# A change to a kernel

A Trainium2 kernel in Tile for eight cores. Each change is traced through the code before it is run; then its result is given, and at the end why.

## The inputs

From the reference program:

~~~python
kernel_name = 'mk_adj_resnorm_d4_adj_r2_63b20f'
~~~

The reference program's inputs, by name, type and shape, before any split over the cores:

~~~text
x: bfloat16 [64, 128, 128]
adj: bfloat16 [64, 128, 128]
L0_gnn_W: bfloat16 [128, 256]
L0_gnn_b: bfloat16 [128]
L1_gnn_W: bfloat16 [128, 128]
L1_gnn_a: bfloat16 [256]
L2_gnn_weight: bfloat16 [128, 128]
L2_gnn_bias: bfloat16 [128]
L3_gnn_W1: bfloat16 [256, 128]
L3_gnn_b1: bfloat16 [128]
L3_gnn_W2: bfloat16 [128, 128]
L3_gnn_b2: bfloat16 [128]
L3_gnn_gamma: bfloat16 [128]
L3_gnn_beta: bfloat16 [128]
~~~

## The kernel

This version passes the check below.

~~~python
from concourse import mybir, bass
from concourse.masks import make_identity
BF = mybir.dt.bfloat16
F32 = mybir.dt.float32
AF = mybir.ActivationFunctionType
ALU = mybir.AluOpType
X = mybir.AxisListType.X
NB = 8
NSTEP = 17
EPS = 1e-5
def input_shard_spec():
    s = ("core_a", "core_b", "hbm")
    return {"x": (s, None, None), "adj": (s, None, None)}
def kernel(tc, ins, outs):
    nc = tc.nc
    V, S, G, T = nc.vector, nc.scalar, nc.gpsimd, nc.tensor
    out = outs[0]
    from contextlib import ExitStack
    with ExitStack() as es:
        cp = es.enter_context(tc.tile_pool(name="const", bufs=1))
        wp = es.enter_context(tc.tile_pool(name="work", bufs=3))
        kp = es.enter_context(tc.tile_pool(name="keep", bufs=5))
        bp = es.enter_context(tc.tile_pool(name="big", bufs=3))
        mp = es.enter_context(tc.tile_pool(name="mt", bufs=4))
        dp = es.enter_context(tc.tile_pool(name="dram", bufs=5, space=bass.MemoryType.DRAM))
        yp = es.enter_context(tc.tile_pool(name="yps", bufs=2, space=bass.MemoryType.PSUM))
        ap = es.enter_context(tc.tile_pool(name="aps", bufs=2, space=bass.MemoryType.PSUM))
        pp = es.enter_context(tc.tile_pool(name="pps", bufs=2, space=bass.MemoryType.PSUM))
        def psum(shape, dt=F32):
            return pp.tile(shape, dt, name="pre", tag="pre")
        S.preload_act_table_set("natural_log_exp_and_others")
        xs = cp.tile([128, NB, 128], BF, name="xs")
        adj = cp.tile([128, NB, 128], BF, name="adj")
        nc.sync.dma_start(out=xs[:, 0, :], in_=ins["x"][0])
        nc.scalar.dma_start(out=adj[:, 0, :], in_=ins["adj"][0])
        w0 = cp.tile([128, 256], BF, name="w0")
        nc.sync.dma_start(out=w0[:], in_=ins["L0_gnn_W"][:, :])
        b0r = cp.tile([1, 128], BF, name="b0r")
        nc.scalar.dma_start(out=b0r[:], in_=ins["L0_gnn_b"][:].unsqueeze(0))
        w1 = cp.tile([128, 129], BF, name="w1")
        nc.sync.dma_start(out=w1[:, 0:128], in_=ins["L1_gnn_W"][:, :])
        a_bc = cp.tile([128, 256], BF, name="a_bc")
        nc.scalar.dma_start(out=a_bc[:], in_=ins["L1_gnn_a"][:].unsqueeze(0).broadcast_to([128, 256]))
        w2 = cp.tile([128, 128], BF, name="w2")
        nc.sync.dma_start(out=w2[:], in_=ins["L2_gnn_weight"][:, :])
        b2l_bc = cp.tile([128, 128], BF, name="b2l_bc")
        nc.scalar.dma_start(out=b2l_bc[:], in_=ins["L2_gnn_bias"][:].unsqueeze(0).broadcast_to([128, 128]))
        w31 = cp.tile([128, 2, 128], BF, name="w31")
        nc.sync.dma_start(out=w31[:], in_=ins["L3_gnn_W1"][:, :].rearrange("(t h) k -> h t k", t=2))
        w32 = cp.tile([128, 128], BF, name="w32")
        nc.scalar.dma_start(out=w32[:], in_=ins["L3_gnn_W2"][:, :])
        b31r = cp.tile([1, 128], BF, name="b31r")
        nc.scalar.dma_start(out=b31r[:], in_=ins["L3_gnn_b1"][:].unsqueeze(0))
        rows = cp.tile([128, 3, 128], BF, name="rows")
        for k, nme in enumerate(["L3_gnn_b2", "L3_gnn_gamma", "L3_gnn_beta"]):
            nc.sync.dma_start(out=rows[:, k, :], in_=ins[nme][:].unsqueeze(0).broadcast_to([128, 128]))
        cols = cp.tile([128, 2], BF, name="cols")
        with nc.allow_non_contiguous_dma(reason="bias columns"):
            nc.sync.dma_start(out=cols[:, 0:1], in_=ins["L3_gnn_b1"][:].unsqueeze(1))
            nc.sync.dma_start(out=cols[:, 1:2], in_=ins["L3_gnn_b2"][:].unsqueeze(1))
        nc.sync.dma_start(out=xs[:, 1:NB, :], in_=ins["x"][1:NB].rearrange("b n d -> n b d"))
        nc.scalar.dma_start(out=adj[:, 1:NB, :], in_=ins["adj"][1:NB].rearrange("b n d -> n b d"))
        ident = cp.tile([128, 128], BF, name="ident")
        make_identity(nc, ident[:])
        ones1 = cp.tile([1, 128], BF, name="ones1")
        V.memset(ones1[:], 1.0)
        onesd = cp.tile([128, 128], BF, name="onesd")
        V.memset(onesd[:], 1.0 / 128)
        p = psum([128, 2, 128], BF)
        T.transpose(p[:, 0, :], w0[:, 0:128], ident[:])
        T.transpose(p[:, 1, :], w0[:, 128:256], ident[:])
        wab = cp.tile([128, 256], BF, name="wab")
        S.copy(wab[:], p[:].rearrange("p a b -> p (a b)"))
        tmpa = cp.tile([128, 2, 128], F32, name="tmpa")
        V.tensor_tensor(tmpa[:], w1[:, 0:128].unsqueeze(1).broadcast_to([128, 2, 128]),
                        a_bc[:].rearrange("p (t o) -> p t o", t=2), ALU.mult)
        wa = cp.tile([128, 2], F32, name="wa")
        V.reduce_sum(wa[:], tmpa[:], axis=X)
        V.tensor_copy(w1[:, 128:129], wa[:, 1:2])
        warep = cp.tile([128, 2, 128], BF, name="warep")
        V.tensor_copy(warep[:], wa[:].unsqueeze(2).broadcast_to([128, 2, 128]))
        mean2 = cp.tile([128, 2], F32, name="mean2")
        V.reduce_sum(mean2[:, 0:1], w32[:], axis=X)
        V.reduce_sum(mean2[:, 1:2], rows[:, 0, :], axis=X)
        V.tensor_scalar(mean2[:], mean2[:], 1.0 / 128, None, ALU.mult)
        w2c = cp.tile([128, 128], BF, name="w2c")
        V.tensor_scalar(w2c[:], w32[:], mean2[:, 0:1], None, ALU.subtract)
        w2g = cp.tile([128, 128], BF, name="w2g")
        V.scalar_tensor_tensor(w2g[:], w32[:], mean2[:, 0:1], rows[:, 1, :], ALU.subtract, ALU.mult)
        b2cg = cp.tile([128, 128], BF, name="b2cg")
        V.scalar_tensor_tensor(b2cg[:], rows[:, 0, :], mean2[:, 1:2], rows[:, 1, :], ALU.subtract, ALU.mult)
        b2col = cp.tile([128, 1], F32, name="b2col")
        V.tensor_scalar(b2col[:], cols[:, 1:2], mean2[:, 1:2], None, ALU.subtract)
        nb1 = cp.tile([128, 1], F32, name="nb1")
        V.tensor_scalar(nb1[:], cols[:, 0:1], -1.0, None, ALU.mult)
        p = psum([128, 128], BF)
        T.transpose(p[:], w2c[:], ident[:])
        w2cT = cp.tile([128, 128], BF, name="w2cT")
        S.copy(w2cT[:], p[:])
        epsc = cp.tile([128, 1], F32, name="epsc")
        V.memset(epsc[:], EPS)
        deg = cp.tile([128, NB], F32, name="deg")
        rdeg = cp.tile([128, NB], F32, name="rdeg")
        dis = cp.tile([128, NB], F32, name="dis")
        for sl in (slice(0, 1), slice(1, NB)):
            n = sl.stop - sl.start
            V.reduce_sum(deg[:, sl], adj[:, sl, :], axis=X)
            V.reciprocal(rdeg[:, sl], deg[:, sl])
            d1 = cp.tile([128, n], F32, name=f"d1{n}")
            G.tensor_scalar(d1[:], deg[:, sl], 1.0, None, ALU.add)
            z1 = cp.tile([128, n], F32, name=f"z1{n}")
            V.tensor_scalar(z1[:], d1[:], 0.0, None, ALU.is_equal)
            G.tensor_tensor(d1[:], d1[:], z1[:], ALU.add)
            S.activation(d1[:], d1[:], AF.Ln)
            S.activation(d1[:], d1[:], AF.Exp, scale=-0.5)
            V.tensor_scalar(z1[:], z1[:], -1.0, 1.0, ALU.mult, ALU.add)
            G.tensor_tensor(dis[:, sl], d1[:], z1[:], ALU.mult)
        mine = cp.tile([128, NB, 128], BF, name="mine")
        def layernorm(r, outap):
            st = wp.tile([128, 6], F32, name="st")
            V.bn_stats(st[:], r)
            mv = wp.tile([128, 2], F32, name="mv")
            V.bn_aggr(mv[:], st[:])
            rs = wp.tile([128, 1], F32, name="rs")
            S.activation(rs[:], mv[:, 1:2], AF.Ln, bias=epsc[:, 0:1])
            S.activation(rs[:], rs[:], AF.Exp, scale=-0.5)
            V.tensor_scalar(outap, r, mv[:, 0:1], rs[:, 0:1], ALU.subtract, ALU.mult)
        def transposed(src, name):
            p = psum([128, 128], BF)
            T.transpose(p[:], src, ident[:])
            t = wp.tile([128, 128], BF, name=name)
            S.copy(t[:], p[:])
            return t
        st_ = {}
        def prelude(b):
            x = xs[:, b, :]
            A = adj[:, b, :]
            p = psum([128, 2, 128], BF)
            T.transpose(p[:, 0, :], x, ident[:])
            T.transpose(p[:, 1, :], A, ident[:])
            xaT = kp.tile([128, 2, 128], BF, name="xaT")
            S.copy(xaT[:], p[:])
            xT, aT = xaT[:, 0, :], xaT[:, 1, :]
            yield 1
            p = psum([128, 256])
            T.matmul(p[:], xT, wab[:], start=True, stop=False)
            T.matmul(p[:, 0:128], ones1[:], b0r[:], start=False, stop=True)
            pu = wp.tile([128, 256], BF, name="pu")
            S.copy(pu[:], p[:])
            p = psum([128, 128])
            T.matmul(p[:], A, pu[:, 128:256], start=True, stop=True)
            t = wp.tile([128, 128], F32, name="t")
            V.scalar_tensor_tensor(t[:], p[:], rdeg[:, b:b + 1], pu[:, 0:128], ALU.mult, ALU.add)
            r = wp.tile([128, 128], F32, name="r")
            V.scalar_tensor_tensor(r[:], t[:], 0.0, x, ALU.max, ALU.add)
            yield 1
            x1 = wp.tile([128, 128], BF, name="x1")
            layernorm(r[:], x1[:])
            yield 1
            x1T = transposed(x1[:], "x1T")
            yield 1
            p = psum([128, 385])
            T.matmul(p[:, 0:128], warep[:, 0, :], x1T[:], start=True, stop=True)
            T.matmul(p[:, 128:256], warep[:, 1, :], x1T[:], start=True, stop=True)
            T.matmul(p[:, 256:385], x1T[:], w1[:], start=True, stop=True)
            nsm = wp.tile([128, 2], F32, name="nsm")
            V.reduce_max(nsm[:, 0:1], p[:, 128:256], axis=X)
            sm = nsm[:, 0:1]
            hx = wp.tile([128, 129], BF, name="hx")
            G.memset(hx[:, 128:129], 1.0)
            S.copy(hx[:, 0:128], p[:, 256:384])
            yield 1
            pq = wp.tile([128, 2], F32, name="pq")
            V.tensor_scalar(pq[:, 0:1], p[:, 384:385], sm, None, ALU.subtract)
            V.tensor_scalar(pq[:, 1:2], pq[:, 0:1], 0.2, None, ALU.mult)
            S.activation(pq[:], pq[:], AF.Exp)
            ab = wp.tile([128, 2, 128], F32, name="ab")
            V.tensor_scalar(ab[:, 0, :], p[:, 0:128], sm, 0.0, ALU.add, ALU.min)
            V.scalar_tensor_tensor(ab[:, 1, :], p[:, 0:128], sm, ab[:, 0, :], ALU.add, ALU.subtract)
            yield 1
            AB = wp.tile([128, 2, 128], BF, name="AB")
            S.activation(AB[:, 0, :], ab[:, 0, :], AF.Exp, scale=0.8)
            S.activation(AB[:, 1, :], ab[:, 1, :], AF.Exp, scale=-0.8)
            ET = wp.tile([128, 128], BF, name="ET")
            t1 = wp.tile([128, 128], BF, name="t1")
            V.tensor_scalar(t1[:], AB[:, 1, :], pq[:, 1:2], None, ALU.mult)
            V.scalar_tensor_tensor(ET[:], AB[:, 0, :], pq[:, 0:1], t1[:], ALU.mult, ALU.max)
            yield 1
            p = psum([128, 257])
            T.matmul(p[:, 0:128], aT, hx[:, 0:128], start=True, stop=True)
            T.matmul(p[:, 128:257], ET[:], hx[:], start=True, stop=True)
            aw = wp.tile([128, 128], F32, name="aw")
            S.copy(aw[:], p[:, 0:128])
            rd = wp.tile([128, 1], F32, name="rd")
            V.reciprocal(rd[:], p[:, 256:257])
            o = wp.tile([128, 128], F32, name="o")
            V.scalar_tensor_tensor(o[:], p[:, 128:256], rd[:, 0:1], aw[:], ALU.mult, ALU.add)
            yield 1
            r = wp.tile([128, 128], F32, name="r")
            V.scalar_tensor_tensor(r[:], o[:], 0.2, o[:], ALU.mult, ALU.max)
            r2 = wp.tile([128, 128], F32, name="r2")
            V.tensor_tensor(r2[:], r[:], x1[:], ALU.add)
            yield 1
            x2 = wp.tile([128, 128], BF, name="x2")
            layernorm(r2[:], x2[:])
            yield 1
            x2T = transposed(x2[:], "x2T")
            xb = wp.tile([128, 128], F32, name="xb")
            G.tensor_tensor(xb[:], x2[:], b2l_bc[:], ALU.add)
            yield 1
            p = psum([128, 128])
            T.matmul(p[:], x2T[:], w2[:], start=True, stop=True)
            s = wp.tile([128, 128], BF, name="s")
            S.activation(s[:], p[:], AF.Copy, scale=dis[:, b:b + 1])
            p = psum([128, 128])
            T.matmul(p[:], aT, s[:], start=True, stop=False)
            T.matmul(p[:], ident[:], s[:], start=False, stop=True)
            r = wp.tile([128, 128], F32, name="r")
            V.scalar_tensor_tensor(r[:], p[:], dis[:, b:b + 1], xb[:], ALU.mult, ALU.add)
            yield 1
            x3 = kp.tile([128, 128], BF, name="x3")
            layernorm(r[:], x3[:])
            yield 1
            x3T = transposed(x3[:], "x3T")
            yield 1
            p = psum([128, 2, 128])
            T.matmul(p[:].rearrange("p a b -> p (a b)"), x3T[:], w31[:].rearrange("p a b -> p (a b)"), start=True, stop=False)
            T.matmul(p[:, 0, :], ones1[:], b31r[:], start=False, stop=True)
            uh = kp.tile([128, 2, 128], BF, name="uh")
            S.copy(uh[:], p[:])
            ud = dp.tile([128, 128], BF, name="ud")
            nc.sync.dma_start(out=ud[:], in_=uh[:, 0, :])
            nhj = kp.tile([128, 128], BF, name="nhj")
            G.tensor_scalar(nhj[:], uh[:, 1, :], -1.0, None, ALU.mult)
            yield 1
            p = psum([128, 2, 128])
            T.matmul(p[:, 0, :], w31[:, 0, :], x3T[:], start=True, stop=True)
            T.matmul(p[:, 1, :], w31[:, 1, :], x3T[:], start=True, stop=True)
            nu = kp.tile([128, 128, 2], BF, name="nu")
            S.activation(nu[:], p[:, 0, :].unsqueeze(2).broadcast_to([128, 128, 2]), AF.Identity, scale=-1.0, bias=nb1[:, 0:1])
            hjT = kp.tile([128, 128], BF, name="hjT")
            S.copy(hjT[:], p[:, 1, :])
            yield 1
            p = psum([128, 128])
            T.matmul(p[:], w2c[:], nu[:, :, 0], start=True, stop=True)
            cT = wp.tile([128, 128], BF, name="cT")
            S.activation(cT[:], p[:], AF.Identity, scale=-1.0, bias=b2col[:, 0:1])
            c2 = kp.tile([128, 128], BF, name="c2")
            G.tensor_tensor(c2[:], cT[:], cT[:], ALU.mult)
            p = psum([128, 128])
            T.matmul(p[:], w2cT[:], cT[:], start=True, stop=True)
            g2 = kp.tile([128, 128], BF, name="g2")
            S.mul(g2[:], p[:], 2.0 / 128)
            st_[b] = dict(x3=x3, aT=aT, uh=uh, nhj=nhj, ud=ud, nu=nu, hjT=hjT, c2=c2, g2=g2)
            yield 1
        def main_chunk(b, q):
            d = st_[b]
            if q == 0:
                mf = bp.tile([128, 128, 128], BF, name="mf")
                d["mf"] = mf
                for h in range(4):
                    nc.sync.dma_start(out=mf[:, h * 32:(h + 1) * 32, :],
                                      in_=d["ud"][h * 32:(h + 1) * 32, :].unsqueeze(0).broadcast_to([128, 32, 128]))
                d["var"] = ap.tile([128, 128], F32, name="acc", tag="acc")
                T.matmul(d["var"][:], onesd[:], d["c2"][:], start=True, stop=False)
            var = d["var"]
            mT = mp.tile([128, 16, 128], BF, name="mT")
            V.tensor_tensor(
                mT[:].rearrange("p i (j t) -> p i j t", t=2),
                d["hjT"][:].rearrange("p (j t) -> p j t", t=2).unsqueeze(1).broadcast_to([128, 16, 64, 2]),
                d["nu"][:, q * 16:(q + 1) * 16, :].unsqueeze(2).broadcast_to([128, 16, 64, 2]), ALU.max)
            for hh in range(2):
                y = yp.tile([128, 8, 128], F32, name="y")
                for k in range(2):
                    T.matmul(y[:, k * 4:(k + 1) * 4, :].rearrange("p a b -> p (a b)"), w2c[:],
                             mT[:, hh * 8 + k * 4:hh * 8 + (k + 1) * 4, :].rearrange("p a b -> p (a b)"), start=True, stop=True)
                sq = mp.tile([128, 8, 128], BF, name="sq")
                S.activation(sq[:], y[:], AF.Square)
                for k in range(8):
                    i = q * 16 + hh * 8 + k
                    T.matmul(var[:, i:i + 1], mT[:, hh * 8 + k, :], d["g2"][:, i:i + 1], start=False, stop=False)
                for k in range(8):
                    i = q * 16 + hh * 8 + k
                    T.matmul(var[:, i:i + 1], sq[:, k, :], onesd[:, 0:1], start=False, stop=(i == 127))
        def main_w(b):
            d = st_[b]
            ve = wp.tile([128, 128], F32, name="ve")
            V.tensor_scalar(ve[:], d["var"][:], 0.0, None, ALU.max)
            S.activation(ve[:], ve[:], AF.Ln, bias=epsc[:, 0:1])
            S.activation(ve[:], ve[:], AF.Exp, scale=-0.5)
            w = wp.tile([128, 128], BF, name="w")
            G.tensor_tensor(w[:], ve[:], d["aT"], ALU.mult)
            d["w"] = w
        def agg_chunk(b, q):
            d = st_[b]
            w = d["w"]
            mf = d["mf"]
            sl = mf[:, q * 16:(q + 1) * 16, :]
            V.tensor_tensor(sl, sl, d["nhj"][:].unsqueeze(1).broadcast_to([128, 16, 128]), ALU.max)
            if q == 0:
                d["z"] = ap.tile([128, 128], F32, name="acc", tag="acc")
                T.matmul(d["z"][:], d["uh"][:, 1, :], w[:], start=True, stop=False)
            for k in range(16):
                i = q * 16 + k
                T.matmul(d["z"][:, i:i + 1], mf[:, i, :], w[:, i:i + 1], start=False, stop=(i == 127))
        def final(b):
            d = st_[b]
            zT = wp.tile([128, 128], BF, name="zT")
            S.copy(zT[:], d["z"][:])
            p = psum([128, 128])
            T.matmul(p[:], zT[:], w2g[:], start=True, stop=False)
            T.matmul(p[:], d["w"][:], b2cg[:], start=False, stop=False)
            T.matmul(p[:], d["aT"], rows[:, 2, :], start=False, stop=True)
            r = wp.tile([128, 128], F32, name="r")
            V.tensor_tensor(r[:], p[:], d["x3"][:], ALU.add)
            layernorm(r[:], mine[:, b, :])
        LOOK = 2
        gens = [prelude(k) for k in range(LOOK)]
        done = False
        while not done:
            done = True
            for gn in gens:
                if next(gn, None) is not None:
                    done = False
        for b in range(NB + 1):
            gen = prelude(b + LOOK) if b + LOOK < NB else iter(())
            acc = 0.0
            for q in range(8):
                if b < NB:
                    main_chunk(b, q)
                if b >= 1:
                    agg_chunk(b - 1, q)
                acc += NSTEP / 8
                while acc >= 1:
                    acc -= 1
                    next(gen, None)
            for _ in gen:
                pass
            if b < NB:
                main_w(b)
            if b >= 1:
                final(b - 1)
        every = cp.tile([128, 8, NB * 128], BF, name="every")
        with tc.collective(replica_groups=[list(range(8))], shared_outs=[every[:]], sems=1) as cc:
            (recv,) = cc.sems
            cc.remote_dma_broadcast_einops(every[:], mine[:].rearrange("p b d -> p (b d)"), remote_sem=recv, repeat="R p f -> S p R f")
            cc.wait_inc(recv, 16, acquire=[every[:]])
        for r in range(8):
            eng = nc.sync if r % 2 == 0 else nc.scalar
            eng.dma_start(out=out[r * NB:(r + 1) * NB].rearrange("b n d -> n b d"),
                          in_=every[:, r, :].rearrange("p (b d) -> p b d", d=128))
~~~

## The check

Each version is built for the chip and then run in the instruction-level simulator with its race detector on. The run must end, and the outputs must be finite and agree with the reference within bounds. A version can fail by a data race, a semaphore race, a deadlock, NaN or inf, wrong values, a read of memory that it has not written, or a refusal by the build. The simulator fills memory that was never written with NaN and refuses most reads of bytes that still belong to an earlier tile. Tile gives a tile its slot at its first write; tiles of one tag take their slots in the order in which the code first writes them, while other ready work may be reordered; a deadlock over slots is found when the kernel is built.

## Change 1, to the kernel above

~~~diff
--- before.py
+++ after.py
@@ -6,7 +6,6 @@
 ALU = mybir.AluOpType
 X = mybir.AxisListType.X
 NB = 8
-NSTEP = 17
 EPS = 1e-5
 def input_shard_spec():
     s = ("core_a", "core_b", "hbm")
@@ -24,113 +23,119 @@
         mp = es.enter_context(tc.tile_pool(name="mt", bufs=4))
         dp = es.enter_context(tc.tile_pool(name="dram", bufs=5, space=bass.MemoryType.DRAM))
         yp = es.enter_context(tc.tile_pool(name="yps", bufs=2, space=bass.MemoryType.PSUM))
-        ap = es.enter_context(tc.tile_pool(name="aps", bufs=2, space=bass.MemoryType.PSUM))
+        ap = es.enter_context(tc.tile_pool(name="aps", bufs=1, space=bass.MemoryType.PSUM))
         pp = es.enter_context(tc.tile_pool(name="pps", bufs=2, space=bass.MemoryType.PSUM))
+        E = mybir.EngineType
+        es.enter_context(tc.manual_schedule(engines={E.PE, E.Activation, E.DVE, E.Pool}))
         def psum(shape, dt=F32):
             return pp.tile(shape, dt, name="pre", tag="pre")
         S.preload_act_table_set("natural_log_exp_and_others")
         xs = cp.tile([128, NB, 128], BF, name="xs")
         adj = cp.tile([128, NB, 128], BF, name="adj")
-        nc.sync.dma_start(out=xs[:, 0, :], in_=ins["x"][0])
-        nc.scalar.dma_start(out=adj[:, 0, :], in_=ins["adj"][0])
         w0 = cp.tile([128, 256], BF, name="w0")
-        nc.sync.dma_start(out=w0[:], in_=ins["L0_gnn_W"][:, :])
         b0r = cp.tile([1, 128], BF, name="b0r")
-        nc.scalar.dma_start(out=b0r[:], in_=ins["L0_gnn_b"][:].unsqueeze(0))
         w1 = cp.tile([128, 129], BF, name="w1")
-        nc.sync.dma_start(out=w1[:, 0:128], in_=ins["L1_gnn_W"][:, :])
         a_bc = cp.tile([128, 256], BF, name="a_bc")
-        nc.scalar.dma_start(out=a_bc[:], in_=ins["L1_gnn_a"][:].unsqueeze(0).broadcast_to([128, 256]))
         w2 = cp.tile([128, 128], BF, name="w2")
-        nc.sync.dma_start(out=w2[:], in_=ins["L2_gnn_weight"][:, :])
         b2l_bc = cp.tile([128, 128], BF, name="b2l_bc")
-        nc.scalar.dma_start(out=b2l_bc[:], in_=ins["L2_gnn_bias"][:].unsqueeze(0).broadcast_to([128, 128]))
         w31 = cp.tile([128, 2, 128], BF, name="w31")
-        nc.sync.dma_start(out=w31[:], in_=ins["L3_gnn_W1"][:, :].rearrange("(t h) k -> h t k", t=2))
         w32 = cp.tile([128, 128], BF, name="w32")
-        nc.scalar.dma_start(out=w32[:], in_=ins["L3_gnn_W2"][:, :])
         b31r = cp.tile([1, 128], BF, name="b31r")
-        nc.scalar.dma_start(out=b31r[:], in_=ins["L3_gnn_b1"][:].unsqueeze(0))
         rows = cp.tile([128, 3, 128], BF, name="rows")
+        cols = cp.tile([128, 2], BF, name="cols")
+        D = nc.sync.dma_start
+        def bc(ap, n):
+            return ap.unsqueeze(0).broadcast_to([128, n])
+        S.dma_start(out=w0[:], in_=ins["L0_gnn_W"][:, :])
+        D(out=xs[:, 0:2, :], in_=ins["x"][0:2].rearrange("b n d -> n b d"))
+        D(out=adj[:, 0:2, :], in_=ins["adj"][0:2].rearrange("b n d -> n b d"))
+        D(out=b0r[:], in_=ins["L0_gnn_b"][:].unsqueeze(0))
+        D(out=w1[:, 0:128], in_=ins["L1_gnn_W"][:, :])
+        D(out=a_bc[:], in_=bc(ins["L1_gnn_a"][:], 256))
+        D(out=w2[:], in_=ins["L2_gnn_weight"][:, :])
+        D(out=b2l_bc[:], in_=bc(ins["L2_gnn_bias"][:], 128))
+        D(out=xs[:, 2:NB, :], in_=ins["x"][2:NB].rearrange("b n d -> n b d"))
+        D(out=adj[:, 2:NB, :], in_=ins["adj"][2:NB].rearrange("b n d -> n b d"))
+        D(out=w31[:], in_=ins["L3_gnn_W1"][:, :].rearrange("(t h) k -> h t k", t=2))
+        D(out=b31r[:], in_=ins["L3_gnn_b1"][:].unsqueeze(0))
+        D(out=w32[:], in_=ins["L3_gnn_W2"][:, :])
         for k, nme in enumerate(["L3_gnn_b2", "L3_gnn_gamma", "L3_gnn_beta"]):
-            nc.sync.dma_start(out=rows[:, k, :], in_=ins[nme][:].unsqueeze(0).broadcast_to([128, 128]))
-        cols = cp.tile([128, 2], BF, name="cols")
+            D(out=rows[:, k, :], in_=bc(ins[nme][:], 128))
         with nc.allow_non_contiguous_dma(reason="bias columns"):
-            nc.sync.dma_start(out=cols[:, 0:1], in_=ins["L3_gnn_b1"][:].unsqueeze(1))
-            nc.sync.dma_start(out=cols[:, 1:2], in_=ins["L3_gnn_b2"][:].unsqueeze(1))
-        nc.sync.dma_start(out=xs[:, 1:NB, :], in_=ins["x"][1:NB].rearrange("b n d -> n b d"))
-        nc.scalar.dma_start(out=adj[:, 1:NB, :], in_=ins["adj"][1:NB].rearrange("b n d -> n b d"))
+            D(out=cols[:, 0:1], in_=ins["L3_gnn_b1"][:].unsqueeze(1))
+            D(out=cols[:, 1:2], in_=ins["L3_gnn_b2"][:].unsqueeze(1))
         ident = cp.tile([128, 128], BF, name="ident")
         make_identity(nc, ident[:])
         ones1 = cp.tile([1, 128], BF, name="ones1")
         V.memset(ones1[:], 1.0)
         onesd = cp.tile([128, 128], BF, name="onesd")
         V.memset(onesd[:], 1.0 / 128)
-        p = psum([128, 2, 128], BF)
-        T.transpose(p[:, 0, :], w0[:, 0:128], ident[:])
-        T.transpose(p[:, 1, :], w0[:, 128:256], ident[:])
-        wab = cp.tile([128, 256], BF, name="wab")
-        S.copy(wab[:], p[:].rearrange("p a b -> p (a b)"))
-        tmpa = cp.tile([128, 2, 128], F32, name="tmpa")
-        V.tensor_tensor(tmpa[:], w1[:, 0:128].unsqueeze(1).broadcast_to([128, 2, 128]),
-                        a_bc[:].rearrange("p (t o) -> p t o", t=2), ALU.mult)
-        wa = cp.tile([128, 2], F32, name="wa")
-        V.reduce_sum(wa[:], tmpa[:], axis=X)
-        V.tensor_copy(w1[:, 128:129], wa[:, 1:2])
-        warep = cp.tile([128, 2, 128], BF, name="warep")
-        V.tensor_copy(warep[:], wa[:].unsqueeze(2).broadcast_to([128, 2, 128]))
-        mean2 = cp.tile([128, 2], F32, name="mean2")
-        V.reduce_sum(mean2[:, 0:1], w32[:], axis=X)
-        V.reduce_sum(mean2[:, 1:2], rows[:, 0, :], axis=X)
-        V.tensor_scalar(mean2[:], mean2[:], 1.0 / 128, None, ALU.mult)
-        w2c = cp.tile([128, 128], BF, name="w2c")
-        V.tensor_scalar(w2c[:], w32[:], mean2[:, 0:1], None, ALU.subtract)
-        w2g = cp.tile([128, 128], BF, name="w2g")
-        V.scalar_tensor_tensor(w2g[:], w32[:], mean2[:, 0:1], rows[:, 1, :], ALU.subtract, ALU.mult)
-        b2cg = cp.tile([128, 128], BF, name="b2cg")
-        V.scalar_tensor_tensor(b2cg[:], rows[:, 0, :], mean2[:, 1:2], rows[:, 1, :], ALU.subtract, ALU.mult)
-        b2col = cp.tile([128, 1], F32, name="b2col")
-        V.tensor_scalar(b2col[:], cols[:, 1:2], mean2[:, 1:2], None, ALU.subtract)
-        nb1 = cp.tile([128, 1], F32, name="nb1")
-        V.tensor_scalar(nb1[:], cols[:, 0:1], -1.0, None, ALU.mult)
-        p = psum([128, 128], BF)
-        T.transpose(p[:], w2c[:], ident[:])
-        w2cT = cp.tile([128, 128], BF, name="w2cT")
-        S.copy(w2cT[:], p[:])
         epsc = cp.tile([128, 1], F32, name="epsc")
         V.memset(epsc[:], EPS)
+        wab = cp.tile([128, 256], BF, name="wab")
+        warep = cp.tile([128, 2, 128], BF, name="warep")
+        w2c = cp.tile([128, 128], BF, name="w2c")
+        w2g = cp.tile([128, 128], BF, name="w2g")
+        b2cg = cp.tile([128, 128], BF, name="b2cg")
+        b2col = cp.tile([128, 1], F32, name="b2col")
+        nb1 = cp.tile([128, 1], F32, name="nb1")
+        w2cT = cp.tile([128, 128], BF, name="w2cT")
         deg = cp.tile([128, NB], F32, name="deg")
         rdeg = cp.tile([128, NB], F32, name="rdeg")
         dis = cp.tile([128, NB], F32, name="dis")
-        for sl in (slice(0, 1), slice(1, NB)):
+        def setup_l0():
+            p = psum([128, 2, 128], BF)
+            T.transpose(p[:, 0, :], w0[:, 0:128], ident[:])
+            T.transpose(p[:, 1, :], w0[:, 128:256], ident[:])
+            S.copy(wab[:], p[:].rearrange("p a b -> p (a b)"))
+        def setup_l1():
+            tmpa = cp.tile([128, 2, 128], F32, name="tmpa")
+            V.tensor_tensor(tmpa[:], w1[:, 0:128].unsqueeze(1).broadcast_to([128, 2, 128]),
+                            a_bc[:].rearrange("p (t o) -> p t o", t=2), ALU.mult)
+            wa = cp.tile([128, 2], F32, name="wa")
+            V.reduce_sum(wa[:], tmpa[:], axis=X)
+            V.tensor_copy(w1[:, 128:129], wa[:, 1:2])
+            V.tensor_copy(warep[:], wa[:].unsqueeze(2).broadcast_to([128, 2, 128]))
+        def setup_l3():
+            mean2 = cp.tile([128, 2], F32, name="mean2")
+            V.reduce_sum(mean2[:, 0:1], w32[:], axis=X)
+            V.reduce_sum(mean2[:, 1:2], rows[:, 0, :], axis=X)
+            V.tensor_scalar(mean2[:], mean2[:], 1.0 / 128, None, ALU.mult)
+            V.tensor_scalar(w2c[:], w32[:], mean2[:, 0:1], None, ALU.subtract)
+            V.scalar_tensor_tensor(w2g[:], w32[:], mean2[:, 0:1], rows[:, 1, :], ALU.subtract, ALU.mult)
+            V.scalar_tensor_tensor(b2cg[:], rows[:, 0, :], mean2[:, 1:2], rows[:, 1, :], ALU.subtract, ALU.mult)
+            V.tensor_scalar(b2col[:], cols[:, 1:2], mean2[:, 1:2], None, ALU.subtract)
+            V.tensor_scalar(nb1[:], cols[:, 0:1], -1.0, None, ALU.mult)
+            p = psum([128, 128], BF)
+            T.transpose(p[:], w2c[:], ident[:])
+            S.copy(w2cT[:], p[:])
+        def setup_deg(sl):
             n = sl.stop - sl.start
             V.reduce_sum(deg[:, sl], adj[:, sl, :], axis=X)
             V.reciprocal(rdeg[:, sl], deg[:, sl])
-            d1 = cp.tile([128, n], F32, name=f"d1{n}")
-            G.tensor_scalar(d1[:], deg[:, sl], 1.0, None, ALU.add)
-            z1 = cp.tile([128, n], F32, name=f"z1{n}")
+        def setup_dis():
+            d1 = cp.tile([128, NB], F32, name="d1")
+            V.tensor_scalar(d1[:], deg[:], 1.0, None, ALU.add)
+            z1 = cp.tile([128, NB], F32, name="z1")
             V.tensor_scalar(z1[:], d1[:], 0.0, None, ALU.is_equal)
-            G.tensor_tensor(d1[:], d1[:], z1[:], ALU.add)
+            V.tensor_tensor(d1[:], d1[:], z1[:], ALU.add)
             S.activation(d1[:], d1[:], AF.Ln)
             S.activation(d1[:], d1[:], AF.Exp, scale=-0.5)
             V.tensor_scalar(z1[:], z1[:], -1.0, 1.0, ALU.mult, ALU.add)
-            G.tensor_tensor(dis[:, sl], d1[:], z1[:], ALU.mult)
-        mine = cp.tile([128, NB, 128], BF, name="mine")
-        def layernorm(r, outap):
+            V.tensor_tensor(dis[:], d1[:], z1[:], ALU.mult)
+        def ln_stats(r):
             st = wp.tile([128, 6], F32, name="st")
             V.bn_stats(st[:], r)
             mv = wp.tile([128, 2], F32, name="mv")
             V.bn_aggr(mv[:], st[:])
+            return mv
+        def ln_rstd(mv):
             rs = wp.tile([128, 1], F32, name="rs")
             S.activation(rs[:], mv[:, 1:2], AF.Ln, bias=epsc[:, 0:1])
             S.activation(rs[:], rs[:], AF.Exp, scale=-0.5)
+            return rs
+        def ln_apply(outap, r, mv, rs):
             V.tensor_scalar(outap, r, mv[:, 0:1], rs[:, 0:1], ALU.subtract, ALU.mult)
-        def transposed(src, name):
-            p = psum([128, 128], BF)
-            T.transpose(p[:], src, ident[:])
-            t = wp.tile([128, 128], BF, name=name)
-            S.copy(t[:], p[:])
-            return t
         st_ = {}
         def prelude(b):
             x = xs[:, b, :]
@@ -138,6 +143,7 @@
             p = psum([128, 2, 128], BF)
             T.transpose(p[:, 0, :], x, ident[:])
             T.transpose(p[:, 1, :], A, ident[:])
+            yield 1
             xaT = kp.tile([128, 2, 128], BF, name="xaT")
             S.copy(xaT[:], p[:])
             xT, aT = xaT[:, 0, :], xaT[:, 1, :]
@@ -145,42 +151,58 @@
             p = psum([128, 256])
             T.matmul(p[:], xT, wab[:], start=True, stop=False)
             T.matmul(p[:, 0:128], ones1[:], b0r[:], start=False, stop=True)
+            yield 1
             pu = wp.tile([128, 256], BF, name="pu")
             S.copy(pu[:], p[:])
+            yield 1
             p = psum([128, 128])
             T.matmul(p[:], A, pu[:, 128:256], start=True, stop=True)
+            yield 1
             t = wp.tile([128, 128], F32, name="t")
             V.scalar_tensor_tensor(t[:], p[:], rdeg[:, b:b + 1], pu[:, 0:128], ALU.mult, ALU.add)
             r = wp.tile([128, 128], F32, name="r")
             V.scalar_tensor_tensor(r[:], t[:], 0.0, x, ALU.max, ALU.add)
+            mv = ln_stats(r[:])
+            yield 1
+            yield 1
+            rs = ln_rstd(mv)
+            yield 1
             yield 1
             x1 = wp.tile([128, 128], BF, name="x1")
-            layernorm(r[:], x1[:])
-            yield 1
-            x1T = transposed(x1[:], "x1T")
+            ln_apply(x1[:], r[:], mv, rs)
+            yield 1
+            p = psum([128, 128], BF)
+            T.transpose(p[:], x1[:], ident[:])
+            yield 1
+            x1T = wp.tile([128, 128], BF, name="x1T")
+            S.copy(x1T[:], p[:])
             yield 1
             p = psum([128, 385])
             T.matmul(p[:, 0:128], warep[:, 0, :], x1T[:], start=True, stop=True)
             T.matmul(p[:, 128:256], warep[:, 1, :], x1T[:], start=True, stop=True)
             T.matmul(p[:, 256:385], x1T[:], w1[:], start=True, stop=True)
-            nsm = wp.tile([128, 2], F32, name="nsm")
-            V.reduce_max(nsm[:, 0:1], p[:, 128:256], axis=X)
+            yield 1
+            nsm = wp.tile([128, 1], F32, name="nsm")
+            V.reduce_max(nsm[:], p[:, 128:256], axis=X)
             sm = nsm[:, 0:1]
             hx = wp.tile([128, 129], BF, name="hx")
             G.memset(hx[:, 128:129], 1.0)
             S.copy(hx[:, 0:128], p[:, 256:384])
             yield 1
+            yield 1
             pq = wp.tile([128, 2], F32, name="pq")
             V.tensor_scalar(pq[:, 0:1], p[:, 384:385], sm, None, ALU.subtract)
             V.tensor_scalar(pq[:, 1:2], pq[:, 0:1], 0.2, None, ALU.mult)
-            S.activation(pq[:], pq[:], AF.Exp)
             ab = wp.tile([128, 2, 128], F32, name="ab")
             V.tensor_scalar(ab[:, 0, :], p[:, 0:128], sm, 0.0, ALU.add, ALU.min)
-            V.scalar_tensor_tensor(ab[:, 1, :], p[:, 0:128], sm, ab[:, 0, :], ALU.add, ALU.subtract)
-            yield 1
+            V.scalar_tensor_tensor(ab[:, 1, :], p[:, 0:128], sm, ab[:, 0, :], ALU.add, ALU.subtract, reverse1=True)
+            yield 1
+            yield 1
+            S.activation(pq[:], pq[:], AF.Exp)
             AB = wp.tile([128, 2, 128], BF, name="AB")
-            S.activation(AB[:, 0, :], ab[:, 0, :], AF.Exp, scale=0.8)
-            S.activation(AB[:, 1, :], ab[:, 1, :], AF.Exp, scale=-0.8)
+            S.activation(AB[:], ab[:], AF.Exp, scale=0.8)
+            yield 1
+            yield 1
             ET = wp.tile([128, 128], BF, name="ET")
             t1 = wp.tile([128, 128], BF, name="t1")
             V.tensor_scalar(t1[:], AB[:, 1, :], pq[:, 1:2], None, ALU.mult)
@@ -189,163 +211,243 @@
             p = psum([128, 257])
             T.matmul(p[:, 0:128], aT, hx[:, 0:128], start=True, stop=True)
             T.matmul(p[:, 128:257], ET[:], hx[:], start=True, stop=True)
+            yield 1
             aw = wp.tile([128, 128], F32, name="aw")
             S.copy(aw[:], p[:, 0:128])
             rd = wp.tile([128, 1], F32, name="rd")
             V.reciprocal(rd[:], p[:, 256:257])
+            yield 1
+            yield 1
             o = wp.tile([128, 128], F32, name="o")
             V.scalar_tensor_tensor(o[:], p[:, 128:256], rd[:, 0:1], aw[:], ALU.mult, ALU.add)
-            yield 1
             r = wp.tile([128, 128], F32, name="r")
             V.scalar_tensor_tensor(r[:], o[:], 0.2, o[:], ALU.mult, ALU.max)
             r2 = wp.tile([128, 128], F32, name="r2")
             V.tensor_tensor(r2[:], r[:], x1[:], ALU.add)
+            mv = ln_stats(r2[:])
+            yield 1
+            yield 1
+            rs = ln_rstd(mv)
+            yield 1
             yield 1
             x2 = wp.tile([128, 128], BF, name="x2")
-            layernorm(r2[:], x2[:])
-            yield 1
-            x2T = transposed(x2[:], "x2T")
+            ln_apply(x2[:], r2[:], mv, rs)
+            yield 1
+            p = psum([128, 128], BF)
+            T.transpose(p[:], x2[:], ident[:])
+            yield 1
+            x2T = wp.tile([128, 128], BF, name="x2T")
+            S.copy(x2T[:], p[:])
             xb = wp.tile([128, 128], F32, name="xb")
             G.tensor_tensor(xb[:], x2[:], b2l_bc[:], ALU.add)
             yield 1
             p = psum([128, 128])
             T.matmul(p[:], x2T[:], w2[:], start=True, stop=True)
+            yield 1
             s = wp.tile([128, 128], BF, name="s")
             S.activation(s[:], p[:], AF.Copy, scale=dis[:, b:b + 1])
+            yield 1
             p = psum([128, 128])
             T.matmul(p[:], aT, s[:], start=True, stop=False)
             T.matmul(p[:], ident[:], s[:], start=False, stop=True)
+            yield 1
             r = wp.tile([128, 128], F32, name="r")
             V.scalar_tensor_tensor(r[:], p[:], dis[:, b:b + 1], xb[:], ALU.mult, ALU.add)
+            mv = ln_stats(r[:])
+            yield 1
+            yield 1
+            rs = ln_rstd(mv)
+            yield 1
             yield 1
             x3 = kp.tile([128, 128], BF, name="x3")
-            layernorm(r[:], x3[:])
-            yield 1
-            x3T = transposed(x3[:], "x3T")
-            yield 1
-            p = psum([128, 2, 128])
-            T.matmul(p[:].rearrange("p a b -> p (a b)"), x3T[:], w31[:].rearrange("p a b -> p (a b)"), start=True, stop=False)
+            ln_apply(x3[:], r[:], mv, rs)
+            yield 1
+            p = psum([128, 128], BF)
+            T.transpose(p[:], x3[:], ident[:])
+            yield 1
+            x3T = wp.tile([128, 128], BF, name="x3T")
+            S.copy(x3T[:], p[:])
+            yield 1
+            pq = psum([128, 4, 128])
+            p, p2 = pq[:, 0:2, :], pq[:, 2:4, :]
+            T.matmul(p.rearrange("p a b -> p (a b)"), x3T[:], w31[:].rearrange("p a b -> p (a b)"), start=True, stop=False)
             T.matmul(p[:, 0, :], ones1[:], b31r[:], start=False, stop=True)
+            T.matmul(p2[:, 0, :], w31[:, 0, :], x3T[:], start=True, stop=True)
+            T.matmul(p2[:, 1, :], w31[:, 1, :], x3T[:], start=True, stop=True)
+            yield 1
             uh = kp.tile([128, 2, 128], BF, name="uh")
-            S.copy(uh[:], p[:])
+            S.copy(uh[:], p)
             ud = dp.tile([128, 128], BF, name="ud")
-            nc.sync.dma_start(out=ud[:], in_=uh[:, 0, :])
+            D(out=ud[:], in_=uh[:, 0, :])
+            mf = bp.tile([128, 128, 128], BF, name="mf")
+            for h in range(4):
+                D(out=mf[:, h * 32:(h + 1) * 32, :],
+                  in_=ud[h * 32:(h + 1) * 32, :].unsqueeze(0).broadcast_to([128, 32, 128]))
             nhj = kp.tile([128, 128], BF, name="nhj")
             G.tensor_scalar(nhj[:], uh[:, 1, :], -1.0, None, ALU.mult)
-            yield 1
-            p = psum([128, 2, 128])
-            T.matmul(p[:, 0, :], w31[:, 0, :], x3T[:], start=True, stop=True)
-            T.matmul(p[:, 1, :], w31[:, 1, :], x3T[:], start=True, stop=True)
             nu = kp.tile([128, 128, 2], BF, name="nu")
-            S.activation(nu[:], p[:, 0, :].unsqueeze(2).broadcast_to([128, 128, 2]), AF.Identity, scale=-1.0, bias=nb1[:, 0:1])
+            S.activation(nu[:], p2[:, 0, :].unsqueeze(2).broadcast_to([128, 128, 2]), AF.Identity, scale=-1.0, bias=nb1[:, 0:1])
             hjT = kp.tile([128, 128], BF, name="hjT")
-            S.copy(hjT[:], p[:, 1, :])
+            S.copy(hjT[:], p2[:, 1, :])
             yield 1
             p = psum([128, 128])
             T.matmul(p[:], w2c[:], nu[:, :, 0], start=True, stop=True)
+            yield 1
             cT = wp.tile([128, 128], BF, name="cT")
             S.activation(cT[:], p[:], AF.Identity, scale=-1.0, bias=b2col[:, 0:1])
             c2 = kp.tile([128, 128], BF, name="c2")
             G.tensor_tensor(c2[:], cT[:], cT[:], ALU.mult)
+            yield 1
             p = psum([128, 128])
             T.matmul(p[:], w2cT[:], cT[:], start=True, stop=True)
+            yield 1
             g2 = kp.tile([128, 128], BF, name="g2")
             S.mul(g2[:], p[:], 2.0 / 128)
-            st_[b] = dict(x3=x3, aT=aT, uh=uh, nhj=nhj, ud=ud, nu=nu, hjT=hjT, c2=c2, g2=g2)
-            yield 1
-        def main_chunk(b, q):
-            d = st_[b]
-            if q == 0:
-                mf = bp.tile([128, 128, 128], BF, name="mf")
-                d["mf"] = mf
-                for h in range(4):
-                    nc.sync.dma_start(out=mf[:, h * 32:(h + 1) * 32, :],
-                                      in_=d["ud"][h * 32:(h + 1) * 32, :].unsqueeze(0).broadcast_to([128, 32, 128]))
-                d["var"] = ap.tile([128, 128], F32, name="acc", tag="acc")
-                T.matmul(d["var"][:], onesd[:], d["c2"][:], start=True, stop=False)
-            var = d["var"]
+            st_[b] = dict(x3=x3, aT=aT, uh=uh, nhj=nhj, mf=mf, nu=nu, hjT=hjT, c2=c2, g2=g2)
+            yield 1
+        mts, sqs = {}, {}
+        def a_chunk(c):
+            d = st_[c // 8]
+            q = c % 8
             mT = mp.tile([128, 16, 128], BF, name="mT")
             V.tensor_tensor(
                 mT[:].rearrange("p i (j t) -> p i j t", t=2),
                 d["hjT"][:].rearrange("p (j t) -> p j t", t=2).unsqueeze(1).broadcast_to([128, 16, 64, 2]),
                 d["nu"][:, q * 16:(q + 1) * 16, :].unsqueeze(2).broadcast_to([128, 16, 64, 2]), ALU.max)
-            for hh in range(2):
-                y = yp.tile([128, 8, 128], F32, name="y")
-                for k in range(2):
-                    T.matmul(y[:, k * 4:(k + 1) * 4, :].rearrange("p a b -> p (a b)"), w2c[:],
-                             mT[:, hh * 8 + k * 4:hh * 8 + (k + 1) * 4, :].rearrange("p a b -> p (a b)"), start=True, stop=True)
-                sq = mp.tile([128, 8, 128], BF, name="sq")
-                S.activation(sq[:], y[:], AF.Square)
-                for k in range(8):
-                    i = q * 16 + hh * 8 + k
-                    T.matmul(var[:, i:i + 1], mT[:, hh * 8 + k, :], d["g2"][:, i:i + 1], start=False, stop=False)
-                for k in range(8):
-                    i = q * 16 + hh * 8 + k
-                    T.matmul(var[:, i:i + 1], sq[:, k, :], onesd[:, 0:1], start=False, stop=(i == 127))
-        def main_w(b):
+            mts[c] = mT
+        def b_half(t):
+            mT = mts[t // 2]
+            hh = t % 2
+            y = yp.tile([128, 8, 128], F32, name="y")
+            for k in range(2):
+                T.matmul(y[:, k * 4:(k + 1) * 4, :].rearrange("p a b -> p (a b)"), w2c[:],
+                         mT[:, hh * 8 + k * 4:hh * 8 + (k + 1) * 4, :].rearrange("p a b -> p (a b)"), start=True, stop=True)
+            return y
+        def sq_half(t, y):
+            sq = mp.tile([128, 8, 128], BF, name="sq")
+            S.activation(sq[:], y[:], AF.Square)
+            sqs[t] = sq
+        def d_half(t):
+            b, hc = divmod(t, 16)
+            d = st_[b]
+            if hc == 0:
+                d["var"] = ap.tile([128, 128], F32, name="var")
+                T.matmul(d["var"][:], onesd[:], d["c2"][:], start=True, stop=False)
+            var = d["var"]
+            mT, sq = mts[t // 2], sqs.pop(t)
+            for k in range(8):
+                i = hc * 8 + k
+                T.matmul(var[:, i:i + 1], mT[:, (t % 2) * 8 + k, :], d["g2"][:, i:i + 1], start=False, stop=False)
+            for k in range(8):
+                i = hc * 8 + k
+                T.matmul(var[:, i:i + 1], sq[:, k, :], onesd[:, 0:1], start=False, stop=(i == 127))
+        def w_1(b):
             d = st_[b]
             ve = wp.tile([128, 128], F32, name="ve")
             V.tensor_scalar(ve[:], d["var"][:], 0.0, None, ALU.max)
+            d["ve"] = ve
+        def w_2(b):
+            d = st_[b]
+            ve = d["ve"]
             S.activation(ve[:], ve[:], AF.Ln, bias=epsc[:, 0:1])
             S.activation(ve[:], ve[:], AF.Exp, scale=-0.5)
-            w = wp.tile([128, 128], BF, name="w")
+            w = kp.tile([128, 128], BF, name="w")
             G.tensor_tensor(w[:], ve[:], d["aT"], ALU.mult)
             d["w"] = w
-        def agg_chunk(b, q):
+        def f_chunk(f):
+            d = st_[f // 8]
+            q = f % 8
+            sl = d["mf"][:, q * 16:(q + 1) * 16, :]
+            V.tensor_tensor(sl, sl, d["nhj"][:].unsqueeze(1).broadcast_to([128, 16, 128]), ALU.max)
+        def g_chunk(b, q):
             d = st_[b]
-            w = d["w"]
-            mf = d["mf"]
-            sl = mf[:, q * 16:(q + 1) * 16, :]
-            V.tensor_tensor(sl, sl, d["nhj"][:].unsqueeze(1).broadcast_to([128, 16, 128]), ALU.max)
+            w, mf = d["w"], d["mf"]
             if q == 0:
-                d["z"] = ap.tile([128, 128], F32, name="acc", tag="acc")
+                d["z"] = ap.tile([128, 128], F32, name="z")
                 T.matmul(d["z"][:], d["uh"][:, 1, :], w[:], start=True, stop=False)
             for k in range(16):
                 i = q * 16 + k
                 T.matmul(d["z"][:, i:i + 1], mf[:, i, :], w[:, i:i + 1], start=False, stop=(i == 127))
-        def final(b):
+        def final(b, ev, cc):
             d = st_[b]
+            yield 1
             zT = wp.tile([128, 128], BF, name="zT")
             S.copy(zT[:], d["z"][:])
+            yield 1
             p = psum([128, 128])
             T.matmul(p[:], zT[:], w2g[:], start=True, stop=False)
             T.matmul(p[:], d["w"][:], b2cg[:], start=False, stop=False)
             T.matmul(p[:], d["aT"], rows[:, 2, :], start=False, stop=True)
+            yield 1
             r = wp.tile([128, 128], F32, name="r")
             V.tensor_tensor(r[:], p[:], d["x3"][:], ALU.add)
-            layernorm(r[:], mine[:, b, :])
+            mv = ln_stats(r[:])
+            yield 1
+            yield 1
+            rs = ln_rstd(mv)
+            yield 1
+            yield 1
+            x4 = kp.tile([128, 128], BF, name="x4")
+            ln_apply(x4[:], r[:], mv, rs)
+            cc.remote_dma_broadcast_einops(ev[:], x4[:], remote_sem=cc.sems[b], repeat="R p f -> S p R f")
+            cc.wait_inc(cc.sems[b], 16, acquire=[ev[:]])
+            (D if b % 2 else S.dma_start)(out=out[:, :, :].rearrange("(r b) n d -> b n r d", b=NB)[b], in_=ev[:])
+            yield 1
         LOOK = 2
         gens = [prelude(k) for k in range(LOOK)]
-        done = False
-        while not done:
-            done = True
+        ph = 0
+        alive = True
+        setup_l0()
+        while alive:
+            alive = False
             for gn in gens:
                 if next(gn, None) is not None:
-                    done = False
-        for b in range(NB + 1):
-            gen = prelude(b + LOOK) if b + LOOK < NB else iter(())
-            acc = 0.0
-            for q in range(8):
-                if b < NB:
-                    main_chunk(b, q)
-                if b >= 1:
-                    agg_chunk(b - 1, q)
-                acc += NSTEP / 8
-                while acc >= 1:
-                    acc -= 1
-                    next(gen, None)
-            for _ in gen:
-                pass
-            if b < NB:
-                main_w(b)
-            if b >= 1:
-                final(b - 1)
-        every = cp.tile([128, 8, NB * 128], BF, name="every")
-        with tc.collective(replica_groups=[list(range(8))], shared_outs=[every[:]], sems=1) as cc:
-            (recv,) = cc.sems
-            cc.remote_dma_broadcast_einops(every[:], mine[:].rearrange("p b d -> p (b d)"), remote_sem=recv, repeat="R p f -> S p R f")
-            cc.wait_inc(recv, 16, acquire=[every[:]])
-        for r in range(8):
-            eng = nc.sync if r % 2 == 0 else nc.scalar
-            eng.dma_start(out=out[r * NB:(r + 1) * NB].rearrange("b n d -> n b d"),
-                          in_=every[:, r, :].rearrange("p (b d) -> p b d", d=128))
+                    alive = True
+            if ph == 0:
+                setup_deg(slice(0, 2))
+            if ph == 3:
+                setup_l1()
+            if ph == 11:
+                setup_deg(slice(2, NB))
+                setup_dis()
+            if ph == 19:
+                setup_l3()
+            ph += 1
+        ftime = {}
+        for f in range(64):
+            ftime.setdefault(int(11 + f * 116 / 63), []).append(f)
+        evs = [cp.tile([128, 8, 128], BF, name=f"ev{b}") for b in range(NB)]
+        with tc.collective(replica_groups=[list(range(8))], shared_outs=[e[:] for e in evs], sems=NB) as cc:
+            live = []
+            a_chunk(0)
+            t = 0
+            while t < 16 * NB + 13 or live:
+                if t % 16 == 0 and t // 16 + LOOK < NB:
+                    live.append(prelude(t // 16 + LOOK))
+                if t >= 28 and (t - 28) % 16 == 0 and (t - 28) // 16 < NB:
+                    b = (t - 28) // 16
+                    live.append(final(b, evs[b], cc))
+                for gn in live:
+                    next(gn, None)
+                if t < 128:
+                    y = b_half(t)
+                    sq_half(t, y)
+                if t >= 18 and (t - 18) % 16 == 0 and (t - 18) // 16 < NB:
+                    w_2((t - 18) // 16)
+                b, q = divmod(t - 20, 16)
+                if 0 <= b < NB and q < 8:
+                    g_chunk(b, q)
+                if 0 <= t - 2 < 128:
+                    d_half(t - 2)
+                if t % 2 == 0 and t // 2 + 1 < 64:
+                    a_chunk(t // 2 + 1)
+                if t >= 17 and (t - 17) % 16 == 0 and (t - 17) // 16 < NB:
+                    w_1((t - 17) // 16)
+                for f in ftime.get(t, ()):
+                    f_chunk(f)
+                nl = []
+                for gn in live:
+                    if next(gn, None) is not None:
+                        nl.append(gn)
+                live = nl
+                t += 1
~~~

### Trace

1. The diff in order:
   - `NSTEP` goes. `aps` drops to `bufs=1` with two tags, `var` and `z`. `tc.manual_schedule` covers PE, Activation, DVE and Pool.
   - Loads are reordered: `w0` on ACT, the rest on SP, with `xs`/`adj` split 0:2 and 2:8.
   - Setup becomes functions `setup_l0`, `l1`, `l3`, `deg` and `dis`. LayerNorm is cut into three pieces.
   - `prelude` gets 46 segments. `ab[:, 1, :]` uses `reverse1=True` and one Exp covers `AB`. Two PSUM tiles merge into `pq` [128,4,128]. The `mf` loads move into `prelude`.
   - The main loop becomes half-chunks indexed by `t`. `w` and `x4` sit in `kp`.
   - One collective with `sems=NB` and eight `ev` tiles replaces `mine` and `every`.

2. PSUM space. `y` is 8*128*4 = 4096 bytes, two banks, and two bufs make 4 banks. `var` and `z` take 512 bytes each, padded to one bank, so 2 banks. `pre` has two bufs, the largest tile being 4*128*4 = 2048 bytes, so 2 banks. The total is 8 of 8, and fits.

3. SBUF. The `ev` tiles take 8*2 KiB, as `every` did. `mine` frees 2 KiB; `x4` and `w` in `kp` add 2.5 KiB, while `w` leaves `wp`. Growth is small.

4. Setup order, with prelude segments counted from 0:
   - `wab` (seg 2) is written by `setup_l0` before the loop.
   - `rdeg` 0:2 (seg 5) is written after round 0.
   - `warep` and `w1[:, 128:129]` (seg 12) come after round 3.
   - `dis` (seg 31) comes after round 11, which first fills `deg[:, 2:8]`, so `setup_dis` reads a full `deg`.
   - `nb1`, `w2c`, `b2col` and `w2cT` (segs 41 to 44) come after round 19.

   Every read follows its writer in code order.

5. Can the fixed order deadlock on the two `pre` slots? In the opening, two preludes run in lockstep. The 385-column tiles are held from seg 12 to seg 15, and segs 13 and 14 allocate nothing. The 257-column tiles are held from 20 to 23, with none between. `setup_l3` allocates after seg 19, when none is held. It closes there.

6. The same in the main loop. A prelude starts every 16 `t` and advances two segments per `t`, so an older one at seg 32+s overlaps a newer one at seg s, s = 0..13.
   - s=0 allocates 32 and 0, both read at s=1.
   - s=2 and s=4 allocate only in the newer one.
   - s=6 allocates 38, read at s=7; s=8 allocates 40, read at s=9.
   - s=10 allocates 42 and 10, read at s=11.
   - s=12 allocates 44 and 12. Seg 44's tile is read at s=13, seg 12's until seg 15, and segs 13 to 15 allocate nothing.

   `final` starts at t%16==12, beside prelude segs 24 to 31. Its `p` is written at the first pass of t=29 and read at the second, beside segs 26 and 27, which allocate none. Never more than two are live, and each third write follows the releasing read in code order.

7. `var` with one slot. `d_half(16b)` runs at t=16b+2. The last, 16b+15, runs at t=16b+17, and `w_1(b)` follows it in the same pass. The next `var` is written at t=16b+18, after that read. `z` is first written at t=20+16b, last at t=27+16b; `zT` reads it at t=28+16b, and the next `z` is at 36+16b. Both close.

8. `mp` slots. `a_chunk(c)` runs at t=2c-2, and `d_half` last reads chunk c at t=2c+3. At the write of c, chunks c-1 and c-2 are live, so 3 of 4. `sq` is written at t and read at t+2, so 3 of 4. `y` is read by the Square directly after its matmuls, so two slots suffice.

9. `bp` has three slots. `mf(2)` is written at t=20 (seg 41). `mf(3)` comes at t=36, and `mf(0)` is last read by `g_chunk(0,7)` at t=27. `mf(4)` at t=52 needs `mf(1)`, last read at t=43. Fine.

10. Do `f_chunk` and `g_chunk` order correctly? f=0 is at t=11 and g at 20. f=7 is at int(23.9)=23 and g at 27. f=63 is at t=127 and g(7,7) at 139. For image 2, `st_[2]` exists at t=22, with `a_chunk(16)` at t=30 and f=16 at t=40. For image 7, `st_[7]` is ready at t=102, `a_chunk(56)` at t=110 and f=56 at t=114. No key is missing, and no slice is aggregated before its maximum. `w_2(b)` at t=18+16b precedes `g_chunk` at 20+16b.

11. Other pools. `xaT` lives from seg 1 to `final` seg 2: when b=5 is written at t=48, b=2, 3 and 4 are live, 4 of 5. In `wp`, `r`, `mv` and `rs` live about four segments. The older prelude holds s=1..5 and the newer s=5..9, so at most two overlap, against three slots. `hx` (13 to 20) and `x1` (9 to 23) overlap no third copy. No slot cycle is found.

12. The `pq` tile. `p` accumulates in columns 0:256, then `p2` starts groups in the same bank. The Trainium skill's PSUM page says `first_mm` clears the bits of the bank, not the data. The additive matmul on `p[:, 0, :]` precedes the `p2` starts on PE, where matmuls complete in order. No later matmul adds to `p`, so its sums survive.

13. Values of `reverse1`. With z = p+sm, `ab0` = min(z,0), and the reversed subtract gives min(z,0)-z = -max(z,0). Scale 0.8 then gives exp(-0.8 max(z,0)), as before. One PSUM tensor is read. That the builder accepts the keyword is not visible in the printed code.

14. The collective. Each `cc.sems[b]` serves one broadcast and one wait of 16, and each `ev[b]` is written once, so increments of different images cannot meet one wait. Each core sends b before waiting for b, in the same order everywhere; a send depends only on earlier waits, so no cross-core cycle forms. The source [128,128] fits one R slot of `ev` [128,8,128]. The output view `(r b) n d -> b n r d` at `[b]` gives rows r*8+b, matching the old layout.

15. Is `x4` safe to reuse? `kp` has five slots, so image 5 takes image 0's slot at t=111, while image 0 was sent at t=31. The broadcast takes `x4[:]` as its source, which the tile tracker sees as a read. How local completion is signalled is not printed. The five-image distance and `wait_inc` between them leave only a modest doubt.

16. Forecast: no certain fault is found. The riskiest new accesses are the single-slot `var`, closed by `w_1` at t=16b+17 before the next `d_half`, and the reuse of `x4`, which rests on tracking of the send. The version should pass.

Verdict before the run: it passes the check (chance of passing: 77 in 100).

### Result

The version passed the check.

## Why change 1 passed

A near version deadlocked:

~~~text
concourse.bass_interp.DeadlockException: Deadlock detected!
Tile pre_182 (needed by I-183, InstMatmult from kernel.py::88) is waiting for a slot of tag 'pre' (without tag= or offset=, a tile's tag is its name) of pool 'pps' (bufs=2); all of that tag's slots are held by pre_176, pre_179.
If the tiles on a line above must be live at the same time, raise bufs= for their tag or give some of them another tag.
Core 0, ins I-184, InstMatmult from kernel.py::89 deadlocked waiting for instruction I-183, InstMatmult from kernel.py::88 to start in instruction I-184
[cut]
~~~

From that version to this one:

~~~diff
--- before.py
+++ after.py
@@ -269,13 +269,13 @@
             S.copy(x3T[:], p[:])
             yield 1
-            p = psum([128, 2, 128])
-            T.matmul(p[:].rearrange("p a b -> p (a b)"), x3T[:], w31[:].rearrange("p a b -> p (a b)"), start=True, stop=False)
+            pq = psum([128, 4, 128])
+            p, p2 = pq[:, 0:2, :], pq[:, 2:4, :]
+            T.matmul(p.rearrange("p a b -> p (a b)"), x3T[:], w31[:].rearrange("p a b -> p (a b)"), start=True, stop=False)
             T.matmul(p[:, 0, :], ones1[:], b31r[:], start=False, stop=True)
-            p2 = psum([128, 2, 128])
             T.matmul(p2[:, 0, :], w31[:, 0, :], x3T[:], start=True, stop=True)
             T.matmul(p2[:, 1, :], w31[:, 1, :], x3T[:], start=True, stop=True)
             yield 1
             uh = kp.tile([128, 2, 128], BF, name="uh")
-            S.copy(uh[:], p[:])
+            S.copy(uh[:], p)
             ud = dp.tile([128, 128], BF, name="ud")
             D(out=ud[:], in_=uh[:, 0, :])
@@ -398,4 +398,5 @@
         ph = 0
         alive = True
+        setup_l0()
         while alive:
             alive = False
@@ -404,5 +405,4 @@
                     alive = True
             if ph == 0:
-                setup_l0()
                 setup_deg(slice(0, 2))
             if ph == 3:
~~~

It holds because `setup_l0()` now runs before `while alive:`. Its `pre` tile is written by two transposes and read by `S.copy(wab[:], ...)` before either prelude takes a slot. Round 0 then writes one `pre` tile per prelude, and `S.copy(xaT[:], p[:])` frees both in round 1.

In the near version `setup_l0()` stood under `if ph == 0:`, after both preludes had written their first tile. `pre` has `bufs=2`, so its tile was a third. The message fits: `pre_182` wants a slot held by `pre_176` and `pre_179`, and I-183 and I-184 correspond to the two `T.transpose` lines of `setup_l0`. The releasing `xaT` copies come after the `wab` copy in ACT's fixed order (`manual_schedule` lists Activation). The `wab` copy needs the blocked transposes, so the cycle closes.

The rule comes from the message and the code: in a fixed order, the read that frees a slot must not queue behind work needing that slot.

The `pq` merge is not what the message names. With separate `p` and `p2`, the second prelude's matmuls would wait for the first's `uh`, `nu` and `hjT` copies, which do not depend on them, so the printed order shows no such cycle (not run alone).

The kernel before the change made the `wab` transposes and copy ahead of any prelude and did not fix engine order.

On a chip. No chip run of this version is shown, and a pass in the simulator leaves that open.

The trace in hindsight. The forecast was right. Steps 5 and 6 decided it: slot counting in fixed order. Step 5 asks the right question but covers only the 385- and 257-column tiles and `setup_l3`; it never tests `setup_l0` against the seg 0 tiles. Step 4 places it before the loop only for `wab`'s value.

On step 14: `wait_inc` itself executes nothing here; the later accesses of its `ev`, such as the output store, wait for the arrivals. Step 15 leans on "`wait_inc` between them", which itself executes nothing.

The recounted slots, banks and `t` values agree. The pass settles `reverse1` for the builder, and the `x4` reuse for the simulator only. Steps 13 and 15 rested on unprinted builder behaviour.

To carry over. When a setup block using a shared PSUM tag is moved among interleaved generators under a fixed engine order, count the slots held at its exact call point and check that each freeing read does not queue behind a read of the new tile.
